# A change to a kernel

A Trainium2 kernel in raw Bass. Each change is traced through the code before it is run; then its result is given, and at the end why.

## The inputs

The reference program's inputs, by name, type and shape:

~~~text
x: float32 [64, 128, 512]
ctx_2048: float32 [64, 128, 512]
L0_attn_Wq: float32 [512, 512]
L0_attn_bq: float32 [512]
L0_attn_Wk: float32 [512, 512]
L0_attn_bk: float32 [512]
L0_attn_Wv: float32 [512, 512]
L0_attn_bv: float32 [512]
L0_attn_Wo: float32 [512, 512]
L0_attn_bo: float32 [512]
L0_xattn_Wi: float32 [1536, 16]
L0_xattn_bi: float32 [16]
L0_xattn_Wf: float32 [1536, 16]
L0_xattn_bf: float32 [16]
L0_xattn_ln_scale: float32 [512]
L0_ffn_select_weight: float32 [8, 512, 8]
L0_ffn_select_mean_diff: float32 [8, 512]
L0_ffn_imp_center: float32 [8]
L0_ffn_imp_slope: float32 [8]
L0_ffn_lora_update: float32 [8, 512, 8]
L0_ffn_lora_degen: float32 [8, 512, 8]
L0_ffn_bias_w: float32 [8, 512]
L0_ffn_debias_w: float32 [8, 512]
~~~

## The kernel

This version passes the check below. Parts that the changes do not touch are left out, as marked.

~~~python
from collections import namedtuple
from contextlib import ExitStack
import concourse.bass as bass
from concourse import mybir
ALU = mybir.AluOpType
ACT = mybir.ActivationFunctionType
AX_X = mybir.AxisListType.X
F32 = mybir.dt.float32
F32R = mybir.dt.float32r
BF16 = mybir.dt.bfloat16
P = 128
NT = 64
E = 512
CH = E // P
H = 16
D = E // H
# ... lines 17 to 22 stand in the diff
NL = NX * NR + NX
LN_EPS = 1e-5
ML_EPS = 1e-6
LAGS = 6
PADS = 7
PEEL = 10
class Tile:
    def __init__(self, k, regs=None, dma=None, u=None):
        self.k, self.regs, self.dma, self.u = k, regs, dma, u
    def older(self, n):
        return Tile(self.k - n, self.regs, self.dma, self.u)
    def parity(self):
        return self.k % 2
    def real(self):
        return self.regs is not None or 0 <= self.k < NT
    def index(self):
        return self.k if self.u is None else self.u * 2 + self.k
def upto(tile, back=0):
    if tile.regs is None:
        return min(max(tile.k + 1 - back, 0), NT)
    return tile.regs[tile.k + 1 - back]
def upto_quarter(tile, j):
    if tile.regs is None:
        return 4 * tile.k + j + 1
    return tile.regs[("quarter", 4 * tile.k + j + 1)]
def landed(tile, pieces):
    if tile.dma is None:
        return 16 * pieces * (tile.k // 2 + 1)
    return tile.dma[(pieces, tile.k // 2 + 1)]
def stored(tile):
    return 16 * tile.k if tile.dma is None else tile.dma[("out", tile.k)]
def bass_decoder(nc, x, ctx, wq, wk, wv, wo, bqkv, bo, rope, ident, mask_l, mask_r, head_rows,
                 w_gate, b_gate, ln_scale, w_expert, debias, degen, expert_rows, out):
    with ExitStack() as stack:
        def sb(name, shape, dt=F32):
            return stack.enter_context(nc.sbuf_tensor(name, shape, dt))
        def sem(name):
            return stack.enter_context(nc.semaphore(name))
        w_high = [sb(f"w{n}_high", [P, CH, E], F32R) for n in "qkvo"]
        w_low = [sb(f"w{n}_low", [P, CH, E], F32R) for n in "qkvo"]
        bias3 = sb("bias3", [P, 3 * E], BF16)
        bias_mid = sb("bias_mid", [1, 3 * E], BF16)
        ones_bf = sb("ones_bf", [P, P], BF16)
# ... lines 66 to 77 stand in the diff
        wx_prod = sb("wx_prod", [P, CH, NW])
        wx_shift = sb("wx_shift", [P, NW])
        degen_sb = sb("degen_sb", [NL, E])
        xrow_sb = sb("xrow_sb", [P, 3, NX])
        half_neg = sb("half_neg", [P, H])
        zeros = sb("zeros", [H, P])
        xb = [sb(f"xb{i}", [P, E]) for i in range(2)]
        xr = [sb(f"xr{i}", [P, E]) for i in range(2)]
        x_high = sb("x_high", [P, CH, P], F32R)
        x_low = sb("x_low", [P, CH, P], F32R)
        QT = sb("QT", [P, E])
        KT = sb("KT", [P, E])
        VT = sb("VT", [P, E])
        VG = sb("VG", [P, CH, P])
# ... lines 92 to 99 left out
        st1 = sb("st1", [P, 6])
        mv1 = sb("mv1", [P, 2])
        ve1 = sb("ve1", [P, 1])
# ... lines 103 to 126 stand in the diff
        h_nn = sb("h_nn", [P, H])
        sq = sb("sq", [P, H, D])
        h_var = sb("h_var", [P, H])
        h_ve = sb("h_ve", [P, H])
        h_rs = sb("h_rs", [P, H])
        r2 = sb("r2", [P, E])
# ... lines 133 to 161 left out
        ve3 = sb("ve3", [P, 1])
        rs3 = sb("rs3", [P, 1])
        yo = sb("yo", [P, E])
# ... lines 165 to 176 stand in the diff
            gate_sb gmax_sb gkey_sb gkmax_sb oh_sb L_sb LT_ps LT_sb Y_ps y3_sb st3_sb mv3_sb
            ve3_sb rs3_sb yo_sb""".split()
        four = "Dx_sb Dm_sb C_sb".split()
        two = "x_in c_in r_in mb_in".split()
# ... lines 181 to 184 left out
        w_in = [[Dx[0][:, i].rearrange("p c n -> p (c n)") for i in range(CH)],
                [Dx[1][:, i].rearrange("p c n -> p (c n)") for i in range(CH)],
                [Mb[0][:, 4 * c:4 * c + 4, :].rearrange("p g n -> p (g n)") for c in range(CH)],
                [Mb[1][:, 4 * c:4 * c + 4, :].rearrange("p g n -> p (g n)") for c in range(CH)]]
        bias_in = [t[0:1, :] for t in (y3[0], y3[1], yo)]
# ... lines 190 to 196 stand in the diff
        ]
        CONST_IN = 16 * len(consts)
        def flat(t):
            return t[:].rearrange("p w v n -> p (w v n)")
        def chunks(t):
            return t[:].rearrange("p c n -> p (c n)")
        def edge(eng, t, *pairs):
            if t.regs is None:
                for semaphore, back in pairs:
                    eng.wait_ge(semaphore, upto(t, back))
        def steps(eng, step, stop=NT):
            for k in range(PEEL):
                step(Tile(k))
            with eng.Fori(PEEL // 2, stop // 2) as u:
                regs = {k: eng.snap(u * 2 + k) for k in range(-LAGS - 2, 3)}
                dma = {(n, k): eng.snap(u * (16 * n) + 16 * n * k) for n in (1, 4) for k in range(-1, 2)}
                dma |= {("out", k): eng.snap(u * 32 + 16 * k) for k in range(-LAGS, 2)}
                for k in range(2):
                    step(Tile(k, regs, dma, u))
            for k in range(stop, NT + LAGS):
                step(Tile(k))
        x_v = x.rearrange("b (u v w) e -> b w v u e", v=4, w=4)
# ... lines 219 to 224 stand in the diff
                for w in range(4):
                    rows = xb[t.parity()][32 * w:32 * w + 32, :]
                    sp.dma_start(rows, x_v[t.index(), w]).then_inc(
                        s.x_in[t.parity()], 16)
            def load_res(t):
                sp.dma_start(xr[t.parity()][:], x[t.index()]).then_inc(s.r_in[t.parity()], 16)
            def load_ctx(t):
                sp.dma_start(cb[t.parity()][:], ctx[t.index()]).then_inc(s.c_in[t.parity()], 16)
            def store(t):
                sp.wait_ge(s.yo_sb, upto(t))
                sp.dma_start(out[t.index()], yo[:]).then_inc(s.y_out, 16)
            def spread_M(t):
                sp.wait_ge(s.M_sb, upto(t))
                edge(sp, t, (s.Dx_sb[3], 2))
                sp.dma_start(m_dram[t.parity()], M_row[:]).then_inc(s.m_out, 16)
                sp.wait_ge(s.m_out, stored(t.older(-1)))
                sp.dma_start(Mb[t.parity()][:], m_dram[t.parity()].unsqueeze(0).broadcast_to([P, H, P])).then_inc(
# ... lines 242 to 244 left out
            load_ctx(Tile(0))
            for n, w in enumerate((wq, wk, wv, wo)):
                for c in range(CH):
                    sp.dma_start(w_in[n][c], w[c * P:(c + 1) * P]).then_inc(s.w_in, 16)
            load_x(Tile(1))
            def step(a):
                n2, n1, c, f = a.older(-2), a.older(-1), a.older(1), a.older(6)
                if n2.real():
# ... lines 253 to 266 stand in the diff
        def _(pe):
            mm = nc.tensor.matmul
            def transposes(dst, src):
                for c in range(CH):
                    last = nc.tensor.transpose(dst[:, c * P:(c + 1) * P], src[:, c * P:(c + 1) * P], id_sb[:])
# ... lines 272 to 285 stand in the diff
                    mm(bank[b][:], high[:, c, :], w_low[n][:, c, :], start=False, stop=False)
                for c in range(CH):
                    last = mm(bank[b][:], low[:, c, :], w_high[n][:, c, :], start=False, stop=c == CH - 1)
# ... lines 289 to 295 stand in the diff
                    pe.wait_ge(s.low_set, 4)
                pe.wait_ge(s.xlow_sb, upto(t))
                edge(pe, t, (s.xhigh_sb, 0), (s.VT_sb, 1), (s.VG_sb, 1), (s.fn1_sb, 5))
                bias(4, 0)
# ... lines 300 to 315 stand in the diff
                transposes(bank[4], VT).then_inc(s.VG_ps, 1)
            def a_S(t):
                for j in range(4):
                    pe.wait_ge(s.C_sb[j], upto(t, 2))
                edge(pe, t, (s.QT_sb, 0), (s.KT_sb, 0), (s.Ohigh_sb, 1), (s.Olow_sb, 1))
                for w in range(4):
                    mm(quad[:, w, 0:P], pair_l[:], pair_r[:], start=True, stop=True, skip_group_check=True)
                for v in range(4):
                    for c in range(4):
                        cols = slice(v * P + 32 * c, v * P + 32 * c + 32)
                        for w in range(4):
                            rows = slice(32 * w, 32 * w + 32)
                            last = mm(quad[32 * c:32 * c + 32, w, 32 * v:32 * v + 32], QT[rows, cols], KT[rows, cols],
                                      start=False, stop=True, skip_group_check=True, tile_position=(32 * w, 32 * c))
                last.then_inc(s.S_ps, 1)
            def a_O(t):
                pe.wait_ge(s.pads_set, PADS)
                pe.wait_ge(s.PT_sb, upto(t))
                pe.wait_ge(s.VG_sb, upto(t))
                edge(pe, t, (s.sub_sb, 0), *[(s.C_sb[j], 2) for j in range(4)])
                for v in range(4):
                    for w in range(4):
                        for c in range(4):
                            rows = slice(32 * c, 32 * c + 32)
                            last = mm(quad[32 * w:32 * w + 32, c, 32 * v:32 * v + 32], VG[rows, v, 32 * w:32 * w + 32],
                                      PT[rows, w, v, :], start=True, stop=True, skip_group_check=True,
                                      tile_position=(32 * c, 32 * w))
                last.then_inc(s.O_ps, 1)
            def a_proj(t):
                pe.wait_ge(s.Olow_sb, upto(t))
                edge(pe, t, (s.Ohigh_sb, 0), (s.cT_sb, 0), (s.xlow_sb, -1), (s.x1T_sb, 1))
                high = O_high[:].rearrange("p (c n) -> p c n", n=P)
                low = O_low[:].rearrange("p (c n) -> p c n", n=P)
                product(5, high, low, 3, True).then_inc(s.proj_ps, 1)
            def m_cT(t):
# ... lines 351 to 381 stand in the diff
                edge(pe, t, (s.x1T_sb, 0), (s.cT_sb, 0), (s.sub_sb, -1), (s.Ohigh_sb, -1), (s.Olow_sb, -1))
                for n in range(CH):
                    for j in range(4):
                        rows = slice(32 * j, 32 * j + 32)
# ... lines 386 to 404 stand in the diff
                pe.wait_ge(s.QT_sb, upto(t, -4))
                edge(pe, t, (s.VT_sb, -3), (s.VG_sb, -3))
                for c in range(CH):
                    last = mm(bank[4][:, 0:NW], x2T[:, c, :], wx_sb[:, c, :], start=(c == 0), stop=(c == CH - 1))
                last.then_inc(s.F_ps, 1)
# ... lines 410 to 420 stand in the diff
            pe.wait_ge(s.pads_set, PADS)
            for c in range(CH):
                last = mm(bank[4][:, 0:NW], ones_f[:], wx_prod[:, c, :], start=(c == 0), stop=(c == CH - 1))
# ... lines 424 to 430 stand in the diff
                    m_gate(c)
# ... lines 432 to 449 stand in the diff
                    x_Y(g)
                if a.real():
                    p_xT(a)
# ... lines 453 to 472 left out
        def _(act):
            go = nc.scalar.activation
            def p_xT(t):
                act.wait_ge(s.xT_ps, upto(t))
                edge(act, t, (s.q_ps, 1), (s.k_ps, 1), (s.v_ps, 1))
                go(chunks(x_high), bank[5][:], ACT.Copy).then_inc(s.xhigh_sb, 1)
            def p_VG(t):
                act.wait_ge(s.VG_ps, upto(t))
                edge(act, t, (s.O_ps, 1))
                go(chunks(VG), bank[4][:], ACT.Copy).then_inc(s.VG_sb, 1)
            def a_exp(t):
                act.wait_ge(s.sub_sb, upto(t))
                edge(act, t, (s.sum_sb, 1), (s.PT_sb, 1))
                go(flat(ex), flat(ex), ACT.Exp).then_inc(s.ex_sb, 1)
            def a_O(t):
                act.wait_ge(s.O_ps, upto(t))
                edge(act, t, (s.proj_ps, 1))
                go(O_high[:].rearrange("p (g c n) -> p c g n", c=4, n=2),
# ... lines 491 to 510 stand in the diff
                act.wait_ge(s.gexp_sb, upto(t))
                edge(act, t, (s.logf_sb, 1))
# ... lines 513 to 526 stand in the diff
                              bias=a_col[t.parity()][:, h:h + 1], scale=-1.0)
                last.then_inc(s.Dx_sb[j], 1)
            def m_Hs(t):
# ... lines 530 to 542 stand in the diff
                go(chunks(x2T), bank[6][:], ACT.Copy).then_inc(s.x2T_sb, 1)
            def x_exp(t):
                act.wait_ge(s.fv_sb, upto(t))
                edge(act, t, (s.fe1_sb, 1))
                go(f_e[:], f_v[:], ACT.Exp, scale=-1.0).then_inc(s.fe_sb, 1)
            def x_LT(t):
                act.wait_ge(s.LT_ps, upto(t))
                edge(act, t, (s.Y_ps, 1))
                go(LT[:], bank[6][0:NL, 0:P], ACT.Copy).then_inc(s.LT_sb, 1)
# ... lines 552 to 555 left out
            for n in range(4):
                for c in range(CH):
                    last = go(w_high[n][:, c, :], w_in[n][c], ACT.Copy)
                last.then_inc(s.high_set, 1)
            act.wait_ge(s.low_set, 4)
            act.wait_ge(s.pads_set, PADS)
# ... lines 562 to 582 stand in the diff
                if e.real():
                    x_x2T(e)
                if c.real():
                    m_Dx(c, 3)
                if b.real():
                    m_x1T(b)
                    m_gs(b)
# ... lines 590 to 599 stand in the diff
            tt = nc.gpsimd.tensor_tensor
            def p_xres(t):
                pool.wait_ge(s.r_in[t.parity()], landed(t, 1))
                pool.wait_ge(s.r1_sb, upto(t, 2))
                tt(xr[t.parity()][:], xr[t.parity()][:], bo_sb[:], ALU.add).then_inc(s.xres_sb, 1)
            def a_scale(t):
                pool.wait_ge(s.rec_sb, upto(t))
                tt(ex[:], ex[:], w_rec[:].unsqueeze(3).broadcast_to([P, 4, 4, 32]), ALU.mult).then_inc(s.exn_sb, 1)
            def m_mask(t, j):
                pool.wait_ge(s.pads_set, PADS)
                pool.wait_ge(s.Dx_sb[j], upto(t))
# ... lines 611 to 616 stand in the diff
                tt(h_rs[:], h_ve[:], half_neg[:], ALU.pow).then_inc(s.hrs_sb, 1)
            def r_y2(t):
                pool.wait_ge(s.y1_sb, upto(t))
                tt(r2[:], r2[:], lns_sb[:], ALU.mult).then_inc(s.y2_sb, 1)
            def r_r2(t):
                pool.wait_ge(s.y2_sb, upto(t))
                edge(pool, t, (s.x1_sb, 0))
                tt(r2[:], r2[:], x1[t.parity()][:], ALU.add).then_inc(s.r2_sb, 1)
            def rsqrt(t, ve, rs, ve_sem, rs_sem, used):
                pool.wait_ge(ve_sem, upto(t))
                edge(pool, t, (used, 1))
# ... lines 628 to 635 stand in the diff
                last = tt(w_low[3][:, c, :], w_in[3][c], w_high[3][:, c, :], ALU.subtract)
            last.then_inc(s.low_set, 1)
            def step(a):
# ... lines 639 to 655 left out
                    r_pow(c)
                if f.real():
                    rsqrt(f, ve3, rs3, s.ve3_sb, s.rs3_sb, s.yo_sb)
# ... lines 659 to 664 stand in the diff
        def _(dve):
            tt = nc.vector.tensor_tensor
            ts = nc.vector.tensor_scalar
            stt = nc.vector.scalar_tensor_tensor
            red = nc.vector.tensor_reduce
            def turn(dst, b):
                return nc.vector.transpose(dst[:].rearrange("p (g h n) -> p h g n", h=H, n=2), bank[b][:])
            def p_QT(t):
                dve.wait_ge(s.q_ps, upto(t))
                edge(dve, t, (s.S_ps, 1))
                turn(QT, 4).then_inc(s.QT_sb, 1)
            def p_KT(t):
                dve.wait_ge(s.k_ps, upto(t))
                edge(dve, t, (s.S_ps, 1))
                turn(KT, 6).then_inc(s.KT_sb, 1)
            def p_VT(t):
                dve.wait_ge(s.v_ps, upto(t))
                edge(dve, t, (s.VG_ps, 1))
                turn(VT, 4).then_inc(s.VT_sb, 1)
            def p_low(t):
                dve.wait_ge(s.xhigh_sb, upto(t))
                edge(dve, t, (s.q_ps, 1), (s.k_ps, 1), (s.v_ps, 1))
                tt(chunks(x_low), bank[5][:], chunks(x_high), ALU.subtract).then_inc(s.xlow_sb, 1)
# ... lines 688 to 691 left out
            def a_sub(t):
                dve.wait_ge(s.max_sb, upto(t))
                edge(dve, t, (s.PT_sb, 1))
                tt(ex[:], scores, neg_max[:].unsqueeze(3).broadcast_to([P, 4, 4, 32]), ALU.add).then_inc(s.sub_sb, 1)
            def a_sum(t):
                dve.wait_ge(s.ex_sb, upto(t))
                red(w_sum[:], ex[:], AX_X, ALU.add).then_inc(s.sum_sb, 1)
# ... lines 699 to 706 left out
            def a_low(t):
                dve.wait_ge(s.Ohigh_sb, upto(t))
                edge(dve, t, (s.proj_ps, 1))
                tt(O_low[:].rearrange("p (g c n) -> p c g n", c=4, n=2),
                   quad[:, :, 0:P].rearrange("p c (g n) -> p c g n", n=2),
                   O_high[:].rearrange("p (g c n) -> p c g n", c=4, n=2), ALU.subtract).then_inc(s.Olow_sb, 1)
            def norm_stats(t, r, st, mv, ve, st_sem, mv_sem, ve_sem):
                edge(dve, t, (ve_sem, 1))
                nc.vector.bn_stats(st[:], r[:]).then_inc(st_sem, 1)
                dve.wait_ge(s.pads_set, PADS)
# ... lines 717 to 719 left out
                ts(ve[:], mv[:, 1:2], LN_EPS, None, ALU.add).then_inc(ve_sem, 1)
            def a_r1(t):
                dve.wait_ge(s.proj_ps, upto(t))
                dve.wait_ge(s.xres_sb, upto(t))
                tt(r1[:], bank[5][:], xr[t.parity()][:], ALU.add).then_inc(s.r1_sb, 1)
            def a_stats(t):
                dve.wait_ge(s.r1_sb, upto(t))
                edge(dve, t, (s.rs1_sb, 1))
                norm_stats(t, r1, st1, mv1, ve1, s.st1_sb, s.mv1_sb, s.ve1_sb)
            def a_x1(t):
                dve.wait_ge(s.rs1_sb, upto(t))
                edge(dve, t, (s.r2_sb, 2), (s.x1T_ps, 2))
                ts(x1[t.parity()][:], r1[:], mv1[:, 0:1], rs1[:], ALU.subtract, ALU.mult).then_inc(s.x1_sb, 1)
            def m_abs(t):
                dve.wait_ge(s.gs_sb, upto(t))
                edge(dve, t, (s.gexp_sb, 1))
                stt(out=g_abs[32:GW, :], in0=gs[32:GW, :], scalar=-1.0, in1=gs[32:GW, :], op0=ALU.mult,
                    op1=ALU.min).then_inc(s.gabs_sb, 1)
            def m_scan(t):
                dve.wait_ge(s.gln_sb, upto(t))
                stt(out=log_f[:], in0=gs[32:GW, :], scalar=0.0, in1=g_ln[32:GW, :], op0=ALU.min,
                    op1=ALU.subtract).then_inc(s.logf_sb, 1)
                dve.wait_ge(s.logf_sb, upto(t))
# ... lines 743 to 769 stand in the diff
                stt(out=h_nn[:], in0=h_n2[:], scalar=ML_EPS, in1=h_n2[:], op0=ALU.mult, op1=ALU.mult).then_inc(s.hnn_sb, 1)
            def r_var(t):
                dve.wait_ge(s.sq_sb, upto(t))
                red(h_var[:], sq[:], AX_X, ALU.add).then_inc(s.hvar_sb, 1)
                dve.wait_ge(s.hvar_sb, upto(t))
                dve.wait_ge(s.hnn_sb, upto(t))
                edge(dve, t, (s.hrs_sb, 1))
                stt(out=h_ve[:], in0=h_var[:], scalar=1.0 / D, in1=h_nn[:], op0=ALU.mult, op1=ALU.add).then_inc(s.hve_sb, 1)
# ... lines 778 to 785 stand in the diff
                norm_stats(t, r2, st2, mv2, ve2, s.st2_sb, s.mv2_sb, s.ve2_sb)
            def r_x2(t):
                dve.wait_ge(s.rs2_sb, upto(t))
                tt(rs2sq[:], rs2[:], rs2[:], ALU.mult).then_inc(s.rs2sq_sb, 1)
                dve.wait_ge(s.y3_sb, upto(t, 2))
                edge(dve, t, (s.x2T_ps, 2))
                ts(x2[t.parity()][:], r2[:], mv2[:, 0:1], rs2[:], ALU.subtract, ALU.mult)
                dve.wait_ge(s.rs2sq_sb, upto(t))
                ts(x2sq[t.parity()][:], mv2[:, 1:2], rs2sq[:], float(E), ALU.mult, ALU.mult).then_inc(s.x2_sb, 1)
            nw = NX * NR
            def x_shift(t):
                dve.wait_ge(s.F_ps, upto(t))
                edge(dve, t, (s.L_sb, 1), (s.fn2_sb, 1))
                tt(fz[:], bank[4][:, 0:2 * nw], wx_shift[:, 0:2 * nw], ALU.subtract).then_inc(s.fz_sb, 1)
                stt(out=f_n1[:], in0=bank[4][:, 2 * nw:NW], scalar=-2.0, in1=wx_shift[:, 2 * nw:NW],
                    op0=ALU.mult, op1=ALU.add).then_inc(s.fn1_sb, 1)
            def x_choose(t):
                dve.wait_ge(s.fz_sb, upto(t))
                tt(fz2[:], fz[:, 0:nw].rearrange("p (n r) -> p n r", r=NR),
                   fz[:, 0:nw].rearrange("p (n r) -> p n r", r=NR), ALU.mult).then_inc(s.fz2_sb, 1)
                dve.wait_ge(s.fn1_sb, upto(t))
                dve.wait_ge(s.x2_sb, upto(t))
                ts(f_n2[:], f_n1[:], x2sq[t.parity()][:], None, ALU.add).then_inc(s.fn2_sb, 1)
                dve.wait_ge(s.fz2_sb, upto(t))
                red(f_sc[:], fz2[:], AX_X, ALU.add)
# ... lines 811 to 813 left out
                tt(f_s[:], f_sc[:], f_n3[:], ALU.mult).then_inc(s.fs_sb, 1)
                dve.wait_ge(s.fs_sb, upto(t))
                tt(f_u[:], f_s[:], xrow_sb[:, 0, :], ALU.subtract).then_inc(s.fu_sb, 1)
                dve.wait_ge(s.fu_sb, upto(t))
                edge(dve, t, (s.fe_sb, 1))
                tt(f_v[:], f_u[:], xrow_sb[:, 1, :], ALU.mult).then_inc(s.fv_sb, 1)
            def x_gate(t):
                dve.wait_ge(s.fe_sb, upto(t))
                ts(f_e1[:], f_e[:], 1.0, None, ALU.add).then_inc(s.fe1_sb, 1)
# ... lines 823 to 827 left out
                stt(out=g_key[:], in0=gate[:], scalar=g_max[:], in1=xrow_sb[:, 2, :], op0=ALU.is_equal,
                    op1=ALU.mult).then_inc(s.gkey_sb, 1)
                edge(dve, t, (s.y3_sb, 2))
                ts(g_rest[t.parity()][:], g_max[:], -1.0, 2.0, ALU.mult, ALU.add)
# ... lines 832 to 835 left out
                ts(L[:, nw:NL], g_key[:], g_kmax[:], g_max[:], ALU.is_equal, ALU.mult).then_inc(s.oh_sb, 1)
                dve.wait_ge(s.oh_sb, upto(t))
                tt(L[:, 0:nw].rearrange("p (n r) -> p n r", r=NR),
                   fz[:, nw:2 * nw].rearrange("p (n r) -> p n r", r=NR),
                   L[:, nw:NL].unsqueeze(2).broadcast_to([P, NX, NR]), ALU.mult).then_inc(s.L_sb, 1)
            def x_y3(t):
# ... lines 842 to 844 left out
                stt(out=y3[t.parity()][:], in0=x2[t.parity()][:], scalar=g_rest[t.parity()][:], in1=bank[6][:],
                    op0=ALU.mult, op1=ALU.add).then_inc(s.y3_sb, 1)
            def x_stats(t):
                dve.wait_ge(s.y3_sb, upto(t))
                edge(dve, t, (s.rs3_sb, 1))
                norm_stats(t, y3[t.parity()], st3, mv3, ve3, s.st3_sb, s.mv3_sb, s.ve3_sb)
            def x_yo(t):
# ... lines 852 to 875 stand in the diff
            ts(bias_in[0], bias_in[0], float(D) ** -0.5, None, ALU.mult).then_inc(s.scale_set, 1)
            dve.wait_ge(s.scale_set, 1)
            for n in range(3):
# ... lines 879 to 881 left out
                tt(bias_rest[n], bias_in[n], bias3[0:1, cols], ALU.subtract).then_inc(s.bias_step, 1)
# ... lines 883 to 886 left out
                tt(bias3[64:65, cols], bias_rest[n], bias_mid[:, cols], ALU.subtract).then_inc(s.bias_step, 1)
            for c in range(CH):
                middle = wx_sb[:, c, 2 * nw:NW]
                tt(wx_prod[:, c, 0:nw].rearrange("p (n r) -> p n r", r=NR),
                   wx_sb[:, c, 0:nw].rearrange("p (n r) -> p n r", r=NR),
                   middle.unsqueeze(2).broadcast_to([P, NX, NR]), ALU.mult)
                last = tt(wx_prod[:, c, nw:2 * nw].rearrange("p (n r) -> p n r", r=NR),
                          wx_sb[:, c, nw:2 * nw].rearrange("p (n r) -> p n r", r=NR),
                          debias_sb[:, c, :].unsqueeze(2).broadcast_to([P, NX, NR]), ALU.mult)
            last.then_inc(s.prod_set, 1)
            tt(wx_prod[:, :, 2 * nw:NW], wx_sb[:, :, 2 * nw:NW], wx_sb[:, :, 2 * nw:NW],
               ALU.mult).then_inc(s.prod_set, 2)
            dve.wait_ge(s.shift_ps, 1)
            nc.vector.tensor_copy(wx_shift[:], bank[4][:, 0:NW]).then_inc(s.shift_set, 1)
            dve.wait_ge(s.shift_set, 1)
            for n in range(3):
                dve.wait_ge(s.high_set, n + 1)
                for c in range(CH):
                    last = tt(w_low[n][:, c, :], w_in[n][c], w_high[n][:, c, :], ALU.subtract)
                last.then_inc(s.low_set, 1)
# ... lines 907 to 959 left out
def kernel(**inputs):
# ... lines 961 to 965 left out
    pair = np.arange(E).reshape(H, D // 2, 2).transpose(0, 2, 1).reshape(E)
    token = np.arange(P) % 32 * 4 + np.arange(P) // 32
    inv = (1.0 / 10000.0 ** (np.arange(0, D, 2, dtype=np.float32) / np.float32(D))).astype(np.float32)
# ... lines 969 to 971 left out
    scale = D ** -0.5
    rope = np.stack([cos2 * scale, sin2 * scale, cos2, sin2], 1).astype(np.float32)
# ... lines 974 to 1016 left out
~~~

## The check

Each version is built for the chip and then run in the instruction-level simulator with its race detector on. The run must end, and the outputs must be finite and agree with the reference within bounds. A version can fail by a data race, a semaphore race, a deadlock, NaN or inf, wrong values, a read of memory that it has not written, or a refusal by the build. The simulator fills memory that was never written with NaN and refuses most reads of bytes that still belong to an earlier tile. The race detector takes semaphore waits and drains, with what follows from them, as order. Queue order serves between TensorE's matmuls and transposes, except in the row-tile case below; on another engine it does not order a compute instruction's write after an earlier compute instruction's read, whatever the distance. It also counts as data races, when nothing orders them, two engines on one PSUM bank and 32-partition quadrant, reads included; two matmuls from different row tiles of one tiling mode into one bank and quadrant; and two Pool instructions in which different Q7 cores both read or both write the same 16 partitions, the cores being counted from each operand's start partition. A wait on an engine's compute instruction covers its earlier compute instructions. Most reads of SBUF or PSUM bytes last written under another tensor's name are refused, padding included.

## Change 1, to the kernel above

~~~diff
--- before.py
+++ after.py
@@ -17,6 +17,8 @@
 HD = D + 1
 G = 16
 GW = 32 + H
+GM = 64 + H
+TW = P + 4
 NX = 8
 NR = 8
 NW = 2 * NX * NR + NX
@@ -66,12 +68,12 @@
         ones_f = sb("ones_f", [P, P])
         bo_sb = sb("bo_sb", [P, E])
         id_sb = sb("id_sb", [P, P])
-        center = sb("center", [P, P])
+        head_t = sb("head_t", [P, TW])
         pair_l = sb("pair_l", [33, P], BF16)
         pair_r = sb("pair_r", [33, P], BF16)
-        wg_sb = sb("wg_sb", [P, 3, CH, GW])
-        wg_ctx = sb("wg_ctx", [P, CH, GW])
-        bg_sb = sb("bg_sb", [GW, 1])
+        wg_sb = sb("wg_sb", [P, 3, CH, GM])
+        wg_ctx = sb("wg_ctx", [P, CH, GM])
+        bg_sb = sb("bg_sb", [GM, 1])
         lns_sb = sb("lns_sb", [P, E])
         wx_sb = sb("wx_sb", [P, CH, NW])
         debias_sb = sb("debias_sb", [P, CH, NX])
@@ -103,24 +105,23 @@
         rs1 = sb("rs1", [P, 1])
         x1 = [sb(f"x1_{i}", [P, E]) for i in range(2)]
         cb = [sb(f"cb{i}", [P, E]) for i in range(2)]
-        c1 = sb("c1", [P, H, HD])
+        c1 = [sb(f"c1_{i}", [P, H, D]) for i in range(2)]
         x1T = [sb(f"x1T{i}", [P, CH, P]) for i in range(2)]
         cT = [sb(f"cT{i}", [P, CH, P]) for i in range(2)]
-        gs = sb("gs", [GW, P])
+        gs = sb("gs", [GM, P])
         g_abs = sb("g_abs", [GW, P])
         g_exp = sb("g_exp", [GW, P])
         g_ln = sb("g_ln", [GW, P])
         log_f = sb("log_f", [H, P])
         Fs = sb("Fs", [H, P])
-        a_row = sb("a_row", [H, P])
         M_row = sb("M_row", [H, P])
-        FM = sb("FM", [H, P])
         Mb = [sb(f"Mb{i}", [P, H, P]) for i in range(2)]
-        a_col = [sb(f"a_col{i}", [P, H]) for i in range(2)]
+        a_col = [sb(f"a_col{i}", [P, GM]) for i in range(2)]
         eFM = [sb(f"eFM{i}", [P, H]) for i in range(2)]
         Dx = [sb(f"Dx{i}", [P, 4, CH, P]) for i in range(2)]
         m_dram = nc.dram_tensor("m_rows", (2, H, P), F32, kind="Internal").ap()
-        Hs = sb("Hs", [P, H, HD])
+        HT = sb("HT", [P, CH, P])
+        Hs = sb("Hs", [P, CH, TW])
         h_n0 = sb("h_n0", [P, H])
         h_n1 = sb("h_n1", [P, H])
         h_n2 = sb("h_n2", [P, H])
@@ -165,12 +166,12 @@
         quad = stack.enter_context(nc.psum_tensor("quad", [P, 4, 512], F32))
         bank = {i: stack.enter_context(nc.psum_tensor(f"bank{i}", [P, 512], F32)) for i in range(4, 8)}
         once = """const_in w_in bias_step prod_set shift_ps scale_set
-            shift_set pads_set high_set low_set center_set""".split()
+            shift_set pads_set high_set low_set center_set mean_set""".split()
         each = """xT_ps xhigh_sb xlow_sb q_ps k_ps v_ps QT_sb KT_sb VT_sb VG_ps VG_sb xres_sb
             S_ps max_sb sub_sb ex_sb sum_sb rec_sb exn_sb PT_sb
             O_ps Ohigh_sb Olow_sb proj_ps r1_sb st1_sb mv1_sb ve1_sb rs1_sb x1_sb
-            x1T_ps x1T_sb cT_ps cT_sb c1_ps c1_sb gate_ps gs_sb gabs_sb gexp_sb gln_sb logf_sb
-            Fs_sb a_sb M_sb FM_sb aT_ps acol_sb QK_ps H_ps Hs_sb sq_sb
+            x1T_ps x1T_sb cT_ps cT_sb c1_sb gate_ps gs_sb gabs_sb gexp_sb gln_sb logf_sb
+            Fs_sb a_sb M_sb FM_sb aT_ps acol_sb QK_ps HT_ps HT_sb H_ps Hs_sb sq_sb
             hn0_sb hn1_sb hn2_sb hnn_sb hvar_sb hve_sb hrs_sb y1_sb y2_sb r2_sb
             st2_sb mv2_sb ve2_sb rs2_sb x2_sb rs2sq_sb
             x2T_ps x2T_sb F_ps fz_sb fz2_sb fn1_sb fn2_sb fn3_sb fs_sb fu_sb fv_sb fe_sb fe1_sb
@@ -190,7 +191,7 @@
         bias_rest = [t[0:1, :] for t in (x1[0], x1[1], x2[0])]
         consts = [
             *[(bias_in[n], bqkv[:, n * E:(n + 1) * E]) for n in range(3)], (bo_sb[:], bo.broadcast_to([P, E])), (id_sb[:], ident),
-            (wg_sb[:], w_gate.rearrange("(m c p) n -> p m c n", p=P, c=CH)), (bg_sb[:], b_gate),
+            (wg_sb[:, :, :, 0:GW], w_gate.rearrange("(m c p) n -> p m c n", p=P, c=CH)), (bg_sb[0:GW], b_gate),
             (lns_sb[:], ln_scale.broadcast_to([P, E])), (wx_sb[:], w_expert.rearrange("(c p) n -> p c n", p=P)),
             (debias_sb[:], debias.rearrange("(c p) n -> p c n", p=P)), (degen_sb[:], degen),
             (xrow_sb[:], expert_rows.unsqueeze(0).broadcast_to([P, 3, NX])),
@@ -219,6 +220,7 @@
         block = stack.enter_context(nc.Block())
         @block.sync
         def _(sp):
+            sp.wait_ge(s.center_set, 1)
             for dst, src in consts:
                 sp.dma_start(dst, src).then_inc(s.const_in, 16)
             def load_x(t):
@@ -253,14 +255,15 @@
                     sp.wait_ge(s.xT_ps, upto(n2, 2))
                     load_x(n2)
                 if n1.real():
-                    sp.wait_ge(s.cT_ps, upto(n1, 2))
-                    load_ctx(n1)
                     sp.wait_ge(s.r1_sb, upto(n1, 2))
                     load_res(n1)
                 if f.real():
                     store(f)
                 if c.real():
                     spread_M(c)
+                if n1.real():
+                    sp.wait_ge(s.c1_sb, upto(n1, 2))
+                    load_ctx(n1)
             steps(sp, step, NT - 2)
             sp.wait_ge(s.y_out, 16 * NT)
         @block.tensor
@@ -272,14 +275,6 @@
                 return last
             def bias(b, n):
                 mm(bank[b][:], ones_bf[:], bias3[:, n * E:(n + 1) * E], start=True, stop=False)
-            def high_part(b, high, n, lo, hi):
-                for c in range(lo, hi):
-                    mm(bank[b][:], high[:, c, :], w_high[n][:, c, :], start=False, stop=False)
-                    mm(bank[b][:], high[:, c, :], w_low[n][:, c, :], start=False, stop=False)
-            def low_part(b, low, n):
-                for c in range(CH):
-                    last = mm(bank[b][:], low[:, c, :], w_high[n][:, c, :], start=False, stop=c == CH - 1)
-                return last
             def product(b, high, low, n, first):
                 for c in range(CH):
                     mm(bank[b][:], high[:, c, :], w_high[n][:, c, :], start=first and c == 0, stop=False)
@@ -289,7 +284,9 @@
                 return last
             def p_xT(t):
                 pe.wait_ge(s.x_in[t.parity()], landed(t, 4))
-                edge(pe, t, (s.cT_sb, 1), (s.r1_sb, 2), (s.x1T_sb, 2))
+                if t.regs is not None or t.k >= 1:
+                    pe.wait_ge(s.cT_sb, upto(t, 1))
+                edge(pe, t, (s.r1_sb, 2), (s.x1T_sb, 2))
                 transposes(bank[5], xb[t.parity()]).then_inc(s.xT_ps, 1)
             def p_q(t):
                 if t.k == 0 and t.regs is None:
@@ -300,16 +297,14 @@
                 product(4, x_high, x_low, 0, False).then_inc(s.q_ps, 1)
             def p_k(t):
                 pe.wait_ge(s.x2T_sb, upto(t, 4))
-                edge(pe, t, (s.xhigh_sb, 0), (s.xlow_sb, 0), (s.Hs_sb, 3), (s.acol_sb, 2), (s.y3_sb, 6), (s.LT_sb, 6))
+                edge(pe, t, (s.xhigh_sb, 0), (s.xlow_sb, 0), (s.Hs_sb, 3), (s.y3_sb, 6), (s.LT_sb, 6))
                 bias(6, 1)
                 product(6, x_high, x_low, 1, False).then_inc(s.k_ps, 1)
             def p_v(t):
-                edge(pe, t, (s.xhigh_sb, 0), (s.xlow_sb, 0), (s.VG_sb, 1), (s.QT_sb, 0), (s.fn1_sb, 4))
+                pe.wait_ge(s.fn1_sb, upto(t, 4))
+                edge(pe, t, (s.xhigh_sb, 0), (s.xlow_sb, 0), (s.VG_sb, 1), (s.QT_sb, 0))
                 bias(4, 2)
-                high_part(4, x_high, 2, 0, 2)
-            def p_v_rest(t):
-                high_part(4, x_high, 2, 2, CH)
-                low_part(4, x_low, 2).then_inc(s.v_ps, 1)
+                product(4, x_high, x_low, 2, False).then_inc(s.v_ps, 1)
             def p_VG(t):
                 pe.wait_ge(s.VT_sb, upto(t))
                 edge(pe, t, (s.QT_sb, 0), (s.fn1_sb, 4))
@@ -351,31 +346,24 @@
                 pe.wait_ge(s.c_in[t.parity()], landed(t, 1))
                 edge(pe, t, (s.xlow_sb, 0), (s.r1_sb, 1), (s.x1T_sb, 1))
                 transposes(bank[5], cb[t.parity()]).then_inc(s.cT_ps, 1)
-            def m_c1(t):
-                edge(pe, t, (s.cT_sb, 0), (s.gs_sb, 0), (s.Hs_sb, 1))
-                for c in range(CH):
-                    last = mm(bank[7][:, c * P:(c + 1) * P], cT[t.parity()][:, c, :], center[:], start=True, stop=True)
-                last.then_inc(s.c1_ps, 1)
             def m_x1T(t):
                 pe.wait_ge(s.x1_sb, upto(t))
                 edge(pe, t, (s.cT_sb, 0), (s.xlow_sb, -1), (s.r1_sb, 0))
                 transposes(bank[5], x1[t.parity()]).then_inc(s.x1T_ps, 1)
             def m_gate(t):
                 pe.wait_ge(s.x1T_sb, upto(t))
-                edge(pe, t, (s.cT_sb, 0), (s.c1_sb, 1), (s.Hs_sb, 2))
+                edge(pe, t, (s.cT_sb, 0), (s.acol_sb, 1), (s.Hs_sb, 2))
                 for n in range(CH):
-                    mm(bank[7][0:GW, 0:P], wg_sb[:, 0, n, :], x1T[t.parity()][:, n, :], start=(n == 0), stop=False)
+                    mm(bank[7][0:GM, 0:P], wg_sb[:, 0, n, :], x1T[t.parity()][:, n, :], start=(n == 0), stop=False)
                 for n in range(CH):
-                    last = mm(bank[7][0:GW, 0:P], wg_ctx[:, n, :], cT[t.parity()][:, n, :], start=False,
+                    last = mm(bank[7][0:GM, 0:P], wg_ctx[:, n, :], cT[t.parity()][:, n, :], start=False,
                               stop=(n == CH - 1))
                 last.then_inc(s.gate_ps, 1)
             def m_aT(t):
-                pe.wait_ge(s.pads_set, PADS)
                 pe.wait_ge(s.FM_sb, upto(t))
                 pe.wait_ge(s.Hs_sb, upto(t, 1))
-                edge(pe, t, (s.y3_sb, 5), (s.x2T_sb, 3), (s.KT_sb, -1), (s.LT_sb, 4))
-                nc.tensor.transpose(bank[6][:, 0:H], a_row[:], id_sb[0:H, 0:H])
-                nc.tensor.transpose(bank[6][:, H:2 * H], FM[:], id_sb[0:H, 0:H]).then_inc(s.aT_ps, 1)
+                edge(pe, t, (s.gs_sb, 0), (s.a_sb, 0), (s.HT_sb, 1))
+                nc.tensor.transpose(bank[7][:, 0:GM], gs[:], id_sb[0:GM, 0:GM]).then_inc(s.aT_ps, 1)
             def m_QK(t):
                 for j in range(3):
                     pe.wait_ge(s.Dm_sb[j], upto(t))
@@ -386,19 +374,29 @@
                         last = mm(quad[:, j, n * P:(n + 1) * P], cT[t.parity()][rows, n, :], x1T[t.parity()][rows, n, :],
                                   start=True, stop=True)
                 last.then_inc(s.QK_ps, 1)
-            def m_H(t):
-                pe.wait_ge(s.LT_sb, upto(t, 3))
+            def m_HT(t):
+                pe.wait_ge(s.c1_sb, upto(t))
                 for j in range(4):
                     pe.wait_ge(s.C_sb[j], upto(t))
-                edge(pe, t, (s.c1_sb, 0), (s.acol_sb, 0), (s.y3_sb, 4), (s.x2T_sb, 2), (s.KT_sb, -2), (s.gs_sb, -1))
-            def heads(t, lo, hi):
-                for h in range(lo, hi):
-                    last = mm(bank[6 + h // 8][:, (h % 8) * HD:(h % 8 + 1) * HD], Dx[t.parity()][:, h % 4, h // 4, :],
-                              c1[:, h, :], start=True, stop=True)
-                return last
+                pe.wait_ge(s.gs_sb, upto(t, -1))
+                edge(pe, t, (s.Hs_sb, 1), (s.acol_sb, 0))
+                for n in range(CH):
+                    for j in range(4):
+                        last = mm(bank[7][32 * j:32 * j + 32, n * P:(n + 1) * P], c1[t.parity()][:, 4 * n + j, :],
+                                  Dx[t.parity()][:, j, n, :], start=True, stop=True, skip_group_check=True,
+                                  tile_position=(0, 32 * j))
+                last.then_inc(s.HT_ps, 1)
+            def m_H(t):
+                pe.wait_ge(s.HT_sb, upto(t))
+                pe.wait_ge(s.LT_sb, upto(t, 3))
+                edge(pe, t, (s.y3_sb, 4), (s.x2T_sb, 2), (s.KT_sb, -2))
+                for n in range(CH):
+                    last = mm(bank[6 + n // 2][:, (n % 2) * TW:(n % 2 + 1) * TW], HT[:, n, :], head_t[:],
+                              start=True, stop=True)
+                last.then_inc(s.H_ps, 1)
             def x_x2T(t):
                 pe.wait_ge(s.x2_sb, upto(t))
-                edge(pe, t, (s.Hs_sb, -1), (s.acol_sb, -2), (s.y3_sb, 2), (s.KT_sb, -3), (s.LT_sb, 2))
+                edge(pe, t, (s.Hs_sb, -1), (s.y3_sb, 2), (s.KT_sb, -3), (s.LT_sb, 2))
                 transposes(bank[6], x2[t.parity()]).then_inc(s.x2T_ps, 1)
             def x_F(t):
                 pe.wait_ge(s.x2T_sb, upto(t))
@@ -410,11 +408,11 @@
             def x_LT(t):
                 pe.wait_ge(s.L_sb, upto(t))
                 pe.wait_ge(s.KT_sb, upto(t, -5))
-                edge(pe, t, (s.Hs_sb, -2), (s.acol_sb, -3), (s.y3_sb, 1), (s.x2T_sb, -1))
+                edge(pe, t, (s.Hs_sb, -2), (s.y3_sb, 1), (s.x2T_sb, -1))
                 nc.tensor.transpose(bank[6][0:NL, 0:P], L[:], id_sb[:]).then_inc(s.LT_ps, 1)
             def x_Y(t):
-                pe.wait_ge(s.acol_sb, upto(t, -4))
-                edge(pe, t, (s.LT_sb, 0), (s.Hs_sb, -3), (s.x2T_sb, -1), (s.KT_sb, -5))
+                pe.wait_ge(s.Hs_sb, upto(t, -3))
+                edge(pe, t, (s.LT_sb, 0), (s.x2T_sb, -1), (s.KT_sb, -5))
                 mm(bank[6][:], LT[:], degen_sb[:], start=True, stop=True).then_inc(s.Y_ps, 1)
             pe.wait_ge(s.const_in, CONST_IN)
             pe.wait_ge(s.prod_set, 3)
@@ -424,7 +422,8 @@
             last.then_inc(s.shift_ps, 1)
             pe.wait_ge(s.shift_set, 1)
             pe.wait_ge(s.bias_step, 15)
-            pe.wait_ge(s.center_set, 11)
+            pe.wait_ge(s.center_set, 12)
+            pe.wait_ge(s.mean_set, 6)
             def step(a):
                 b, c, d, e, f, g = [a.older(n) for n in range(1, 7)]
                 if c.real():
@@ -432,18 +431,15 @@
                 if b.real():
                     a_S(b)
                 if d.real():
-                    m_H(d)
-                    heads(d, 0, 5)
+                    m_HT(d)
                 if b.real():
                     p_v(b)
                 if d.real():
-                    heads(d, 5, H).then_inc(s.H_ps, 1)
-                if b.real():
-                    p_v_rest(b)
+                    m_H(d)
+                if b.real():
                     m_cT(b)
                 if c.real():
                     m_aT(c)
-                    m_c1(c)
                 if b.real():
                     p_VG(b)
                 if g.real():
@@ -491,20 +487,20 @@
                    quad[:, :, 0:P].rearrange("p c (g n) -> p c g n", n=2), ACT.Copy).then_inc(s.Ohigh_sb, 1)
             def m_cT(t):
                 act.wait_ge(s.cT_ps, upto(t))
-                edge(act, t, (s.c1_ps, 2), (s.gate_ps, 2), (s.QK_ps, 2))
+                edge(act, t, (s.gate_ps, 2), (s.QK_ps, 2))
                 go(chunks(cT[t.parity()]), bank[5][:], ACT.Copy).then_inc(s.cT_sb, 1)
-            def m_c1(t):
-                act.wait_ge(s.c1_ps, upto(t))
+            def m_HT(t):
+                act.wait_ge(s.HT_ps, upto(t))
                 edge(act, t, (s.H_ps, 1))
-                go(c1[:, :, 0:D], bank[7][:].rearrange("p (h d) -> p h d", d=D), ACT.Copy).then_inc(s.c1_sb, 1)
+                go(chunks(HT), bank[7][:], ACT.Copy).then_inc(s.HT_sb, 1)
             def m_x1T(t):
                 act.wait_ge(s.x1T_ps, upto(t))
                 edge(act, t, (s.gate_ps, 2), (s.QK_ps, 2))
                 go(chunks(x1T[t.parity()]), bank[5][:], ACT.Copy).then_inc(s.x1T_sb, 1)
             def m_gs(t):
                 act.wait_ge(s.gate_ps, upto(t))
-                edge(act, t, (s.gabs_sb, 1), (s.logf_sb, 1), (s.a_sb, 1))
-                go(gs[:], bank[7][0:GW, 0:P], ACT.Identity, bias=bg_sb[:]).then_inc(s.gs_sb, 1)
+                edge(act, t, (s.aT_ps, 1))
+                go(gs[:], bank[7][0:GM, 0:P], ACT.Identity, bias=bg_sb[:]).then_inc(s.gs_sb, 1)
             def m_softplus(t):
                 act.wait_ge(s.gabs_sb, upto(t))
                 go(g_exp[32:GW, :], g_abs[32:GW, :], ACT.Exp).then_inc(s.gexp_sb, 1)
@@ -513,14 +509,14 @@
                 go(g_ln[32:GW, :], g_exp[32:GW, :], ACT.Ln, bias=1.0).then_inc(s.gln_sb, 1)
             def m_acol(t):
                 act.wait_ge(s.aT_ps, upto(t))
-                edge(act, t, (s.hn0_sb, 2))
-                go(a_col[t.parity()][:], bank[6][:, 0:H], ACT.Copy)
-                go(eFM[t.parity()][:], bank[6][:, H:2 * H], ACT.Exp, scale=-1.0).then_inc(s.acol_sb, 1)
+                edge(act, t, (s.hn0_sb, 2), (s.c1_sb, 2))
+                go(a_col[t.parity()][:], bank[7][:, 0:GM], ACT.Copy)
+                go(eFM[t.parity()][:], bank[7][:, 32:32 + H], ACT.Exp, scale=-1.0).then_inc(s.acol_sb, 1)
             def m_Dx(t, j):
                 if j == 2:
                     act.wait_ge(s.mb_in[t.parity()], landed(t, 1))
                     act.wait_ge(s.acol_sb, upto(t))
-                    act.wait_ge(s.H_ps, upto(t, 2))
+                    act.wait_ge(s.HT_ps, upto(t, 2))
                 for n in range(CH):
                     h = 4 * n + j
                     last = go(Dx[t.parity()][:, j, n, :], Mb[t.parity()][:, h, :], ACT.Exp,
@@ -530,13 +526,13 @@
                 act.wait_ge(s.H_ps, upto(t))
                 edge(act, t, (s.hn1_sb, 1), (s.y1_sb, 1))
                 for m in range(2):
-                    last = go(Hs[:, 8 * m:8 * m + 8, :], bank[6 + m][:, 0:8 * HD].rearrange("p (h d) -> p h d", d=HD),
+                    last = go(Hs[:, 2 * m:2 * m + 2, :], bank[6 + m][:, 0:2 * TW].rearrange("p (c n) -> p c n", n=TW),
                               ACT.Copy)
                 last.then_inc(s.Hs_sb, 1)
             def r_sq(t):
                 act.wait_ge(s.Hs_sb, upto(t))
                 edge(act, t, (s.hvar_sb, 1))
-                go(sq[:], Hs[:, :, 0:D], ACT.Square).then_inc(s.sq_sb, 1)
+                go(sq[:].rearrange("p (c j) d -> p c (j d)", j=4), Hs[:, :, 0:P], ACT.Square).then_inc(s.sq_sb, 1)
             def x_x2T(t):
                 act.wait_ge(s.x2T_ps, upto(t))
                 edge(act, t, (s.F_ps, 1))
@@ -562,21 +558,22 @@
             def step(a):
                 b, c, d, e, f = [a.older(n) for n in range(1, 6)]
                 if d.real():
+                    m_Hs(d)
+                if b.real():
+                    m_cT(b)
+                if d.real():
                     r_sq(d)
                 if f.real():
                     x_exp(f)
                 if b.real():
-                    m_cT(b)
+                    p_VG(b)
                 if c.real():
                     m_acol(c)
-                if b.real():
-                    p_VG(b)
                 if a.real():
                     p_xT(a)
                 if b.real():
                     a_O(b)
                 if c.real():
-                    m_c1(c)
                     m_Dx(c, 2)
                     m_Dx(c, 0)
                     m_Dx(c, 1)
@@ -590,10 +587,10 @@
                     m_softplus(b)
                 if f.real():
                     x_LT(f)
+                if c.real():
+                    m_HT(c)
                 if a.real():
                     a_exp(a)
-                if c.real():
-                    m_Hs(c)
             steps(act, step)
         @block.gpsimd
         def _(pool):
@@ -611,6 +608,13 @@
                 nc.gpsimd.affine_select(Dx[t.parity()][:, j], Dx[t.parity()][:, j], compare_op=ALU.is_ge, fill=0.0, base=0,
                                         pattern=[[0, CH], [1, P]],
                                         channel_multiplier=-1).then_inc(s.Dm_sb[j], 1)
+            def m_c1(t):
+                pool.wait_ge(s.acol_sb, upto(t))
+                pool.wait_ge(s.c_in[t.parity()], landed(t, 1))
+                pool.wait_ge(s.HT_ps, upto(t, 2))
+                tt(c1[t.parity()][:, :, 0:D - 1], cb[t.parity()][:].rearrange("p (h d) -> p h d", d=D)[:, :, 0:D - 1],
+                   a_col[t.parity()][:, 64:GM].unsqueeze(2).broadcast_to([P, H, D - 1]),
+                   ALU.subtract).then_inc(s.c1_sb, 1)
             def r_pow(t):
                 pool.wait_ge(s.hve_sb, upto(t))
                 edge(pool, t, (s.y1_sb, 1))
@@ -628,8 +632,17 @@
                 tt(rs[:], ve[:], half_neg[:, 0:1], ALU.pow).then_inc(rs_sem, 1)
             pool.wait_ge(s.const_in, CONST_IN)
             nc.gpsimd.memset(half_neg[:], -0.5).then_inc(s.pads_set, 1)
-            nc.gpsimd.memset(c1[:], 1.0).then_inc(s.pads_set, 1)
-            tt(wg_ctx[:], wg_sb[:, 1], wg_sb[:, 2], ALU.add).then_inc(s.pads_set, 1)
+            for i in range(2):
+                last = nc.gpsimd.memset(c1[i][:], 1.0)
+            last.then_inc(s.pads_set, 1)
+            nc.gpsimd.memset(wg_sb[:, 0, :, GW:GM], 0.0).then_inc(s.mean_set, 1)
+            nc.gpsimd.memset(wg_ctx[:, :, GW:GM], 0.0).then_inc(s.mean_set, 1)
+            for j in range(4):
+                pool.wait_ge(s.mean_set, 2 + j)
+                place = wg_ctx[32 * j:32 * j + 32].rearrange("p c n -> p (c n)")[:, 64 + j:CH * GM:GM + 4]
+                nc.gpsimd.memset(place, 1.0 / D).then_inc(s.mean_set, 1)
+            pool.wait_ge(s.mean_set, 6)
+            tt(wg_ctx[:, :, 0:GW], wg_sb[:, 1, :, 0:GW], wg_sb[:, 2, :, 0:GW], ALU.add).then_inc(s.pads_set, 1)
             pool.wait_ge(s.pads_set, PADS)
             pool.wait_ge(s.high_set, 4)
             for c in range(CH):
@@ -659,6 +672,7 @@
                 if c.real():
                     r_y2(c)
                 if b.real():
+                    m_c1(b)
                     m_mask(b, 2)
             steps(pool, step)
         @block.vector
@@ -743,27 +757,28 @@
                 nc.vector.tensor_tensor_scan(Fs[:], log_f[:], zeros[:], 0.0, ALU.add,
                                              ALU.add).then_inc(s.Fs_sb, 1)
                 dve.wait_ge(s.Fs_sb, upto(t))
-                edge(dve, t, (s.aT_ps, 1))
-                tt(a_row[:], gs[0:H, :], Fs[:], ALU.subtract).then_inc(s.a_sb, 1)
+                tt(gs[0:H, :], gs[0:H, :], Fs[:], ALU.subtract).then_inc(s.a_sb, 1)
                 dve.wait_ge(s.a_sb, upto(t))
                 if t.regs is not None or t.k >= 1:
                     dve.wait_ge(s.m_out, stored(t))
-                nc.vector.tensor_tensor_scan(M_row[:], a_row[:], a_row[:], -3.0e38, ALU.max,
+                nc.vector.tensor_tensor_scan(M_row[:], gs[0:H, :], gs[0:H, :], -3.0e38, ALU.max,
                                              ALU.max).then_inc(s.M_sb, 1)
                 dve.wait_ge(s.M_sb, upto(t))
-                tt(FM[:], Fs[:], M_row[:], ALU.add).then_inc(s.FM_sb, 1)
+                tt(gs[32:GW, :], Fs[:], M_row[:], ALU.add).then_inc(s.FM_sb, 1)
             def m_C(t, j):
                 dve.wait_ge(s.QK_ps, upto(t))
                 dve.wait_ge(s.Dm_sb[j], upto(t))
                 stt(out=Dx[t.parity()][:, j], in0=quad[:, j, :].rearrange("p (c n) -> p c n", n=P),
                     scalar=float(D) ** -0.5, in1=Dx[t.parity()][:, j], op0=ALU.mult, op1=ALU.mult).then_inc(s.C_sb[j], 1)
+            def quads(t):
+                return t[:].rearrange("p (c j) -> p c j", j=4)
             def r_norm(t):
                 dve.wait_ge(s.Hs_sb, upto(t))
                 dve.wait_ge(s.acol_sb, upto(t))
-                stt(out=h_n0[:], in0=Hs[:, :, D], scalar=-1.0, in1=eFM[t.parity()][:], op0=ALU.mult,
+                stt(out=quads(h_n0), in0=Hs[:, :, P:TW], scalar=-1.0, in1=quads(eFM[t.parity()]), op0=ALU.mult,
                     op1=ALU.max).then_inc(s.hn0_sb, 1)
                 dve.wait_ge(s.hn0_sb, upto(t))
-                tt(h_n1[:], Hs[:, :, D], h_n0[:], ALU.max).then_inc(s.hn1_sb, 1)
+                tt(quads(h_n1), Hs[:, :, P:TW], quads(h_n0), ALU.max).then_inc(s.hn1_sb, 1)
                 dve.wait_ge(s.hn1_sb, upto(t))
                 ts(h_n2[:], h_n1[:], ML_EPS, 1e18, ALU.add, ALU.min).then_inc(s.hn2_sb, 1)
                 dve.wait_ge(s.hn2_sb, upto(t))
@@ -778,8 +793,9 @@
             def r_y(t):
                 dve.wait_ge(s.hrs_sb, upto(t))
                 dve.wait_ge(s.x2_sb, upto(t, 1))
-                tt(r2[:].rearrange("p (h d) -> p h d", d=D), Hs[:, :, 0:D],
-                   h_rs[:].unsqueeze(2).broadcast_to([P, H, D]), ALU.mult).then_inc(s.y1_sb, 1)
+                tt(r2[:].rearrange("p (c j d) -> p c j d", j=4, d=D),
+                   Hs[:, :, 0:P].rearrange("p c (j d) -> p c j d", d=D),
+                   quads(h_rs).unsqueeze(3).broadcast_to([P, CH, 4, D]), ALU.mult).then_inc(s.y1_sb, 1)
             def r_stats(t):
                 dve.wait_ge(s.r2_sb, upto(t))
                 edge(dve, t, (s.rs2_sb, 1))
@@ -852,24 +868,27 @@
                 dve.wait_ge(s.rs3_sb, upto(t))
                 dve.wait_ge(s.y_out, stored(t))
                 ts(yo[:], y3[t.parity()][:], mv3[:, 0:1], rs3[:], ALU.subtract, ALU.mult).then_inc(s.yo_sb, 1)
+            nc.vector.memset(bg_sb[:], 0.0).then_inc(s.center_set, 1)
             nc.vector.memset(bias3[:], 0.0)
             nc.vector.memset(zeros[:], 0.0).then_inc(s.pads_set, 1)
             nc.vector.memset(ones_f[:], 1.0).then_inc(s.pads_set, 1)
             nc.vector.memset(ones_bf[:], 1.0).then_inc(s.pads_set, 1)
             nc.vector.memset(pair_l[:], 0.0).then_inc(s.center_set, 1)
             nc.vector.memset(pair_r[:], 0.0).then_inc(s.center_set, 1)
-            nc.vector.memset(center[:], 0.0).then_inc(s.center_set, 1)
-            dve.wait_ge(s.center_set, 3)
+            nc.vector.memset(head_t[:], 0.0).then_inc(s.center_set, 1)
+            dve.wait_ge(s.center_set, 4)
             for n in range(2):
                 row = slice(32 * n, 32 * n + 1)
                 nc.vector.memset(pair_l[row, :].rearrange("p (g n) -> p g n", n=2)[:, :, n], 1.0).then_inc(s.center_set, 1)
                 last = nc.vector.memset(pair_r[row, :].rearrange("p (g n) -> p g n", n=2)[:, :, 1 - n], -1e30)
                 last.then_inc(s.center_set, 1)
             for i in range(4):
-                nc.vector.memset(center[32 * i:32 * i + 32, 32 * i:32 * i + 32], -1.0 / D).then_inc(s.center_set, 1)
+                column = 32 * i + D - 1
+                nc.vector.memset(head_t[32 * i:32 * i + 32, column:column + 1], -1.0).then_inc(s.center_set, 1)
             dve.wait_ge(s.const_in, CONST_IN)
-            dve.wait_ge(s.center_set, 11)
-            tt(center[:], center[:], id_sb[:], ALU.add).then_inc(s.pads_set, 1)
+            dve.wait_ge(s.center_set, 12)
+            nc.vector.tensor_copy(head_t[:, P:TW], id_sb[:, D - 1:P:D])
+            tt(head_t[:, 0:P], head_t[:, 0:P], id_sb[:], ALU.add).then_inc(s.pads_set, 1)
             dve.wait_ge(s.w_in, 16 * 4 * CH)
             for c in range(CH):
                 ts(w_in[0][c], w_in[0][c], float(D) ** -0.5, None, ALU.mult)
~~~

### Trace

1. Hunks in order.
- Constants: GM = 80, TW = 132.
- Buffers: `center` becomes `head_t` [P,132]; `wg_sb`, `wg_ctx`, `bg_sb`, `gs`, `a_col` widen to 80; `c1` becomes two [P,16,32] buffers; `a_row` and `FM` go; `HT` is added; `Hs` becomes [P,4,132].
- Semaphores: `mean_set`, `HT_ps`, `HT_sb` added, `c1_ps` removed.
- Const DMAs go to slices, behind `center_set` 1. SP's `load_ctx` moves after `spread_M` and waits on `c1_sb`.
- PE: `p_xT` and `p_v` get explicit waits; `m_c1` goes; `m_aT` moves to bank 7; `m_HT` is new; `m_H` multiplies by `head_t`; `x_Y` waits on `Hs_sb`.
- ACT: `m_HT` replaces `m_c1`, `m_acol` reads bank 7, `m_Hs` goes to the next step's start.
- Pool: `m_c1` and the set-up memsets. DVE: `gs` in place, new head layout, `head_t` set-up.

2. Set-up counts. `center_set`: bg, pair_l, pair_r, head_t give 4; the pair rows give 4; the head_t columns give 4; total 12, as waited. `mean_set`: 2 + 4 = 6. `pads_set`: three DVE memsets, the head_t add, half_neg, c1, wg_ctx = 7 = PADS. SP's wait for 1 is met by the `bg_sb` memset, so the DMA into `bg_sb[0:GW]` follows it.

3. Do the Pool memsets collide between Q7 cores? `place` starts at partition 32*j, so for j of 1 to 3 cores 0 and 1 write partitions that other cores wrote in the full memset. `pool.wait_ge(s.mean_set, 2 + j)` puts each after its predecessors, and `wait_ge(s.mean_set, 6)` comes before the add. The Trainium skill's GPSIMD page asks for such a semaphore wait where the later Pool instruction reads those partitions; for two writes the rule is the check's.

4. Indices of `place`: start 64+j, step 84, limit 320. For j=0: 64, 148, 232, 316; for j=3: 67, 151, 235, 319. Chunk c gets column 64+4c+j, the head of partitions 32j..32j+31. Four elements each, in bounds; gate row 64+h is the mean of context head h. x1's weights there are zeroed, and columns 48..63 of `wg_ctx` too. All 80 rows of `gs` are defined, since `bg_sb` is zero above 48.

5. Algebra. `c1` holds centred values in 31 columns and 1.0 in column 31. HT row 32j+31 is then the sum of weights. In `head_t`, column 32i+31 holds -1 on its block plus identity, so 0 on row 32i+31: minus the sum of the 31 others, which is the missing centred value. Columns 128..131 take `id_sb[:, 31:128:32]`, selecting the weight sums. `Hs[:, c, 32j+d]` is head 4c+j, matching `quads` and the r2 view.

6. Bank 7 in PE step a: gate(a-2), HT(a-3), H(a-3), aT(a-2).
- Is gate(a-2) ordered after acol(a-3), its edge being absent in the loop? It waits `x1T_sb` of a-2; ACT issues that after acol(a-3) in ACT step a-1, and a wait covers earlier ACT work. Hs(a-4) opens that same step.
- HT(a-3) waits `gs_sb` with back -1, which is gs(a-2), so the gate read is over. H waits `HT_sb`; aT waits `Hs_sb` of a-3. Each overwrite has its line.

7. HT matmuls: K=128, M=32, output at partitions 32*j with `tile_position=(0, 32 * j)`. One row tile, four column tiles in four quadrants. Each output is a single start/stop group, so clearing a quadrant's written bits for the next n loses nothing. H's 264 columns per bank fit 512.

8. In-place `gs`. Does writing `gs[32:GW]` race with `m_abs` or the log_f read? DVE waits `logf_sb`, then `Fs_sb`, `a_sb`, `M_sb` before it; those reads are earlier and covered. Inputs Fs and M_row share quadrant 0. aT waits `FM_sb`. The next gs write waits `gate_ps`, whose matmul follows aT on PE, so the transpose's read has ended as well.

9. New WARs in the loop.
- c1(t) waits `HT_ps` of t-2.
- `a_col`: acol(t) waits aT_ps(t), behind Hs(t-1), H(t-1), and HT(t-1)'s wait for `c1_sb` t-1; so Pool's read at t-2 is done, and ACT's own Dx reads at t-2 precede Hs(t-1).
- `HT`: the ACT copy at t follows Hs(t-1), which waited H_ps(t-1).
- Dx(t) waits `HT_ps` t-2, now the reader of Dx.
- `Hs` against ACT's Square read: Hs(t) waits H(t), behind HT_sb(t), which ACT issues after r_sq(t-1).
- `cb`: load(t) waits c1(t-2). That waited acol(t-2), and ACT's cT(t-2) is earlier with its `cT_ps` wait, so the PE read is covered too.

10. Reads by DVE of Hs at t-1 and of eFM at t-2 depend on DVE step order, which is left out. Hs keeps its place between a_exp and r_sq in the ACT queue, and H still follows the `C_sb` waits, so the printed change removes no cover there.

11. Removed waits. The old `acol_sb` wait in `x_Y` also covered cT(b) on ACT; `p_xT` now waits `cT_sb` explicitly. `p_v` waits `fn1_sb` explicitly for bank 4. `m_aT` loses its `pads_set` wait, while PE's preamble still has it. KT before H on bank 6 is held by `x_LT`'s wait `upto(t, -5)` one step earlier. Y's bank 6 is held by Hs(a-3).

12. Deadlock? PE H(a-3) in step a waits ACT's HT copy at the end of ACT step a-1, which needs HT(a-3), earlier on PE. HT needs c1(a-3), from Pool after acol(a-3), in ACT step a-1 before the copy. In Pool, c1 sits before mask 2, which already depended on acol. a_exp, now behind the HT copy, needs S, issued before HT. SP at step a waits c1(a-1) only after spreading M(a-1); c1(a-1) needs aT(a-1) in PE step a+1 behind cT(a), whose context was requested in SP step a-1. No cycle. At the ends, tile 63's `gs_sb` wait clamps to 64, and the first tiles wait for 0. Register keys used lie within -8..2.

13. Space. Per partition: head_t +16, c1 +1984, a_row and FM -1024, HT +2048, wg_sb +1536, wg_ctx +512, a_col +512: +5584 bytes. The total cannot be formed because declarations are left out; the printed ones suggest room without proving it.

14. Every suspicion on the printed lines closed. The riskiest new access is HT and H sharing bank 7 with the gate and aT; `pe.wait_ge(s.gs_sb, upto(t, -1))` and the `HT_sb` wait close it. Remaining doubt lies in the unseen DVE order and the space total. The forecast is a pass.

Verdict before the run: it passes the check (chance of passing: 82 in 100).

### Result

The version passed the check. It also gave the right result on a Trainium2 chip.

## Why change 1 passed

A near version failed with a data race:

~~~text
PsumBankConflict: PSUM bank conflict (core 0): PE WRITE(bank4) and the earlier DVE READ(bank4) both use PSUM bank 4, partitions 0-31, and nothing orders them: the earlier instruction is DVE instruction #470 and engine PE is only synchronized with DVE instructions through #467.
Prior Instruction I-7121 : DVE TensorScalarPtr out=[dt.float32@f_n1_set:[[8, 128], [1, 8]]] in=[dt.float32@bank4_set+128:[[512, 128], [1, 8]], -2, dt.float32@wx_shift_set+128:[[136, 128], [1, 8]]] op0=AluOpType.mult reverse0=False op1=AluOpType.add reverse1=False apply_transpose=False is_tensor_scalar_addr=False is_scalar_tensor_tensor=True is_tensor_tensor_scan=False negate_second_output=False  update:S[fn1_sb]++1
[cut]
~~~

From that version to this one:

~~~diff
--- before.py
+++ after.py
@@ -285,5 +285,7 @@
             def p_xT(t):
                 pe.wait_ge(s.x_in[t.parity()], landed(t, 4))
-                edge(pe, t, (s.cT_sb, 1), (s.r1_sb, 2), (s.x1T_sb, 2))
+                if t.regs is not None or t.k >= 1:
+                    pe.wait_ge(s.cT_sb, upto(t, 1))
+                edge(pe, t, (s.r1_sb, 2), (s.x1T_sb, 2))
                 transposes(bank[5], xb[t.parity()]).then_inc(s.xT_ps, 1)
             def p_q(t):
@@ -300,5 +302,6 @@
                 product(6, x_high, x_low, 1, False).then_inc(s.k_ps, 1)
             def p_v(t):
-                edge(pe, t, (s.xhigh_sb, 0), (s.xlow_sb, 0), (s.VG_sb, 1), (s.QT_sb, 0), (s.fn1_sb, 4))
+                pe.wait_ge(s.fn1_sb, upto(t, 4))
+                edge(pe, t, (s.xhigh_sb, 0), (s.xlow_sb, 0), (s.VG_sb, 1), (s.QT_sb, 0))
                 bias(4, 2)
                 product(4, x_high, x_low, 2, False).then_inc(s.v_ps, 1)
~~~

The easiest place to break was PSUM bank 4. In step a, `p_v` of tile a-1 overwrites it, and DVE reads it in `x_shift` of tile a-5. An `edge` entry emits a wait only when `t.regs is None`, so inside the loop that order must come from another wait.

The former `m_H` ran before `p_v` and waited `LT_sb` of tile a-6. ACT issues `x_LT` after `m_softplus`, which waits on DVE's `gabs_sb`, so that wait likely covered the DVE read as well; the DVE order is not printed. The change moves the `LT_sb` wait behind `p_v`. `m_HT`'s `gs_sb` wait stops earlier in the ACT queue.

`pe.wait_ge(s.fn1_sb, upto(t, 4))` now waits directly for tile a-5. The near version had only the edge. Its message names DVE instruction #470, the `f_n1` read of bank 4 that increments `fn1_sb`, with PE synchronized only through #467. The PE writer is cut; `p_v` is likely.

The same diff turns the `cT_sb` edge of `p_xT` into a wait that also holds in the loop: `x_Y` now waits `Hs_sb` of a-3, which ACT issues before `m_cT` of a-1. A failure without that line alone is not run.

The rule, from the check: two engines on one PSUM bank and quadrant need an order.

The trace in hindsight. The forecast was right. Step 11 decided it: it found the explicit `fn1_sb` wait for bank 4, and it traced the old `acol_sb` wait to cT(b), tile a-1, which recounts correctly. It did not say what had covered bank 4 before. Step 14 ranked bank 7 as the riskiest, while the near version broke on bank 4.

Recounted and correct: `center_set` 12, `mean_set` 6, PADS 7, the `place` columns up to 319 and the growth of 5584 bytes.

Steps 10 and 13 rested on left-out lines. The result settles both doubts for this version: no race on `Hs` or `eFM` was reported, and the buffers fit. The chip result is a separate run and also came out right.

To carry over. When a change moves or replaces a wait on one engine, list which reads on other engines that wait covered indirectly in the loop, and check that each next write to the same PSUM bank still has a wait in the loop, outside `edge`.
